# A change to a kernel

A Trainium2 kernel in Tile. Each change is traced through the code before it is run; then its result is given, and at the end why.

## The inputs

From the reference program:

~~~python
kernel_name = 'mk_macaron_d1_jaxref_r4_38c966'
~~~

The reference program's inputs, by name, type and shape:

~~~text
L0_attn_x: float32 [4, 512, 512]
L0_attn_w_in: float32 [2560, 512]
L0_attn_w_out: float32 [512, 512]
L0_ffn_switch_w: float32 [8, 262144]
L0_ffn_switch_b: float32 [8]
L0_ffn_w1: float32 [8, 32, 32]
L0_ffn_b1: float32 [8, 32]
L0_ffn_w2: float32 [8, 32, 32]
L0_ffn_b2: float32 [8, 32]
L0_ffn_w3: float32 [512, 512]
L0_ffn_b3: float32 [512]
~~~

## The kernel

This version passes the check below.

~~~python
from contextlib import ExitStack
import concourse.bass as bass
import concourse.tile as tile
from concourse import mybir
from concourse.masks import make_identity
from concourse._compat import with_exitstack
F32 = mybir.dt.float32
F32R = mybir.dt.float32r
I32 = mybir.dt.int32
AF = mybir.ActivationFunctionType
ALU = mybir.AluOpType
AX = mybir.AxisListType
P = 128
B, S, D = 4, 512, 512
H = 16
HD = D // H
DR = 16
E = 8
NST = S // P
NKC = D // P
CHUNK = 64
LN_EPS = 1e-5
RMS_EPS = 1.1920928955078125e-07
PMIN = 1e-6
RSQRT_SEED = float(0x5F3759DF)
NSET = 2
@with_exitstack
def kernel_body(
    ctx: ExitStack,
    tc: tile.TileContext,
    x: bass.AP,
    w_in: bass.AP,
    w_out: bass.AP,
    switch_w: bass.AP,
    switch_b: bass.AP,
    w1e: bass.AP,
    w2e: bass.AP,
    b12e: bass.AP,
    w3: bass.AP,
    b3: bass.AP,
    out: bass.AP,
):
    nc = tc.nc
    const = ctx.enter_context(tc.tile_pool(name="const", bufs=1))
    big = ctx.enter_context(tc.tile_pool(name="big", bufs=4))
    wts = ctx.enter_context(tc.tile_pool(name="wts", bufs=14))
    stg = ctx.enter_context(tc.tile_pool(name="stg", bufs=2))
    sp = ctx.enter_context(tc.tile_pool(name="sp", bufs=29))
    small = ctx.enter_context(tc.tile_pool(name="small", bufs=2))
    ps_mm = ctx.enter_context(tc.tile_pool(name="ps_mm", bufs=5, space=bass.MemoryType.PSUM))
    ps_aux = ctx.enter_context(tc.tile_pool(name="ps_aux", bufs=3, space=bass.MemoryType.PSUM))
    def mm_bank(name):
        return ps_mm.tile([P, 512], F32, tag="mm", name=name)
    def aux_bank(name):
        return ps_aux.tile([P, 512], F32, tag="aux", name=name)
    def slot(name, dtype=F32):
        return sp.tile([P, 512], dtype, tag="s", name=name)
    x_t = {}
    NPC = D // (2 * HD)
    def load_sw(stage, st):
        t = big.tile([P, NPC, E * 2 * HD], F32, tag="big", name=f"sw{stage}_{st}")
        for i in range(0, NPC, 2):
            nc.sync.dma_start(t[:, i : i + 2, :], switch_w[st, :, i : i + 2, :])
        return t.rearrange("p i (e d) -> p i e d", e=E)
    def load_x(st):
        for b in range(B):
            t = const.tile([P, D], F32, tag=f"x{st}_{b}", name=f"x{st}_{b}")
            nc.sync.dma_start(t, x[b, st * P : (st + 1) * P, :])
            x_t[b, st] = t
    sw1 = []
    for xs in ((0,), (1, 2), (3,), ()):
        for st in xs:
            load_x(st)
        sw1.append(load_sw(1, len(sw1)))
    swb = const.tile([P, E], F32, tag="swb", name="swb")
    nc.scalar.dma_start(swb, switch_b.partition_broadcast(P))
    hb3 = const.tile([P, D], F32, tag="hb3", name="hb3")
    nc.scalar.dma_start(hb3, b3.partition_broadcast(P))
    w1_t = const.tile([P, HD, E], F32, tag="w1_t", name="w1_t")
    w2_t = const.tile([P, HD, E], F32, tag="w2_t", name="w2_t")
    b12_t = const.tile([P, 2, E], F32, tag="b12_t", name="b12_t")
    for j in range(4):
        r = slice(j * HD, (j + 1) * HD)
        nc.scalar.dma_start(w1_t[r], w1e)
        nc.scalar.dma_start(w2_t[r], w2e)
        nc.scalar.dma_start(b12_t[r], b12e)
    ident = const.tile([P, P], F32, tag="ident", name="ident")
    make_identity(nc, ident)
    ones = const.tile([P, P], F32, tag="ones", name="ones")
    nc.gpsimd.memset(ones, 1.0)
    rms_eps = const.tile([P, 1], F32, tag="rms_eps", name="rms_eps")
    nc.gpsimd.memset(rms_eps, RMS_EPS)
    two = const.tile([P, 1], F32, tag="two", name="two")
    nc.gpsimd.memset(two, 2.0)
    lower = const.tile([P, E, E], F32, tag="lower", name="lower")
    nc.gpsimd.memset(lower, 1.0)
    nc.gpsimd.affine_select(
        out=lower,
        in_=lower,
        pattern=[[1, E], [-1, E]],
        compare_op=ALU.is_gt,
        fill=0.0,
        base=0,
        channel_multiplier=0,
    )
    diag = const.tile([P, DR], F32, tag="diag", name="diag")
    nc.vector.tensor_reduce(
        diag, ident.rearrange("p (j d i) -> p d j i", d=DR, i=2), AX.XY, ALU.add
    )
    head = const.tile([P, 4], F32, tag="head", name="head")
    nc.vector.tensor_reduce(head, ident.rearrange("p (j d) -> p j d", d=HD), AX.X, ALU.add)
    pair = const.tile([P, 2], F32, tag="pair", name="pair")
    nc.vector.tensor_add(pair, head[:, 0:2], head[:, 2:4])
    batch = {n: const.tile([P, n], F32, tag=f"batch{n}", name=f"batch{n}") for n in (2, 4)}
    rows = ident.rearrange("p (a d i) -> p a i d", a=2, i=2)
    for a in range(2):
        nc.vector.tensor_reduce(batch[4][:, 2 * a : 2 * a + 2], rows[:, a], AX.X, ALU.add)
    nc.vector.tensor_add(batch[2], batch[4][:, 0:2], batch[4][:, 2:4])
    hm = const.tile([P, 4, 8], F32, tag="hm", name="hm")
    nc.vector.tensor_scalar(
        hm, head.unsqueeze(2).to_broadcast([P, 4, 8]), 1.0 / HD, None, ALU.mult
    )
    spread = const.tile([P, B, 4, HD], F32R, tag="spread", name="spread")
    for b in range(B):
        nc.vector.tensor_copy(
            spread[:, b],
            ident[:, b * HD : (b + 1) * HD]
            .rearrange("p (j r) -> p j r", r=8)[:, :, 0:1]
            .to_broadcast([P, 4, HD]),
        )
    nc.gpsimd.tensor_scalar(hb3, hb3, 0.5, None, ALU.mult)
    bds = []
    for i in range(NSET):
        hi = const.tile([P, 2, P], F32R, tag=f"bdh{i}", name=f"bdh{i}")
        lo = const.tile([P, 2, P], F32R, tag=f"bdl{i}", name=f"bdl{i}")
        w2d = const.tile([P, 2, HD], F32, tag=f"bd2{i}", name=f"bd2{i}")
        for t in (hi, lo, w2d):
            nc.gpsimd.memset(t.bitcast(F32) if t.dtype == F32R else t, 0.0)
        bds.append((hi, lo, w2d))
    def split(src, hi, lo, lo_engine):
        nc.scalar.copy(hi, src)
        lo_engine.tensor_tensor(lo, src, hi, ALU.subtract)
    def load_split(src, name):
        f = stg.tile([P, 512], F32, tag="stg", name=f"{name}_f")
        nc.sync.dma_start(f, src)
        hi = wts.tile([P, 512], F32R, tag="w", name=f"{name}_h")
        lo = wts.tile([P, 512], F32R, tag="w", name=f"{name}_l")
        split(f, hi, lo, nc.gpsimd)
        return hi, lo
    def mm3(ps, a, b, first, last):
        (ah, al), (bh, bl) = a, b
        nc.tensor.matmul(ps, lhsT=ah, rhs=bh, start=first, stop=False)
        nc.tensor.matmul(ps, lhsT=ah, rhs=bl, start=False, stop=False)
        nc.tensor.matmul(ps, lhsT=al, rhs=bh, start=False, stop=last)
    class Norm:
        def __init__(self, srcs, name):
            self.srcs = srcs
            self.r, self.nb = layer_norm(srcs, name)
        def apply(self, i, out, cols=slice(None)):
            nc.scalar.activation(
                out,
                self.srcs[i][:, cols],
                AF.Identity,
                bias=self.nb[:, i : i + 1],
                scale=self.r[:, i : i + 1],
            )
    def layer_norm(srcs, name):
        mv = small.tile([P, 4, 2], F32, tag="mv", name=f"mv_{name}")
        for i, src in enumerate(srcs):
            stats = small.tile([P, nc.vector.BN_STATS_DIM], F32, tag="stats", name=f"st_{name}_{i}")
            nc.vector.bn_stats(stats, src)
            nc.vector.bn_aggr(mv[:, i, :], stats)
        v = small.tile([P, 4], F32, tag="ln_v", name=f"v_{name}")
        nc.vector.tensor_scalar(v, mv[:, :, 1], LN_EPS, None, ALU.add)
        r = small.tile([P, 4], F32, tag="ln_r", name=f"r_{name}")
        nc.vector.tensor_scalar(
            r.bitcast(I32), v.bitcast(I32), -0.5, RSQRT_SEED, ALU.mult, ALU.add
        )
        t = small.tile([P, 4], F32, tag="ln_t", name=f"t_{name}")
        for _ in range(3):
            nc.vector.tensor_mul(t, r, r)
            nc.vector.scalar_tensor_tensor(t, t, -0.5, v, ALU.mult, ALU.mult)
            nc.vector.scalar_tensor_tensor(r, t, 1.5, r, ALU.add, ALU.mult)
        nb = small.tile([P, 4], F32, tag="ln_n", name=f"n_{name}")
        nc.vector.scalar_tensor_tensor(nb, mv[:, :, 0], -1.0, r, ALU.mult, ALU.mult)
        return r, nb
    class Features:
        def __init__(self, xls, name, keep):
            self.xls, self.name, self.keep = xls, name, keep
            self.X = big.tile([P, 2, NKC, S], F32R, tag="big", name=f"X_{name}")
            self.kept = []
        def chunk(self, kc):
            tp = aux_bank(f"tp_{self.name}_{kc}")
            for st in range(NST):
                nc.tensor.transpose(
                    tp[:, st * P : (st + 1) * P], self.xls(st, kc), ident
                )
            split(tp, self.X[:, 0, kc, :], self.X[:, 1, kc, :], nc.vector)
            if self.keep:
                xf = slot(f"xf_{self.name}_{kc}")
                nc.scalar.copy(xf, tp)
                self.kept.append(xf)
        def part(self, kc):
            return self.X[:, 0, kc, :], self.X[:, 1, kc, :]
    class Router:
        def __init__(self, stage, bs):
            self.stage, self.bs = stage, bs
            self.acc = mm_bank(f"acc{stage}")
        def tokens(self, st, sw):
            pairs = self.bs[::2]
            ng = 4 // len(pairs)
            n = D // DR // ng
            for gg in range(n):
                for q in range(4):
                    g = gg * ng + q % ng
                    half, gh = divmod(g, D // DR // 2)
                    sub = D // DR // NPC
                    nc.tensor.matmul(
                        self.acc[q * HD : (q + 1) * HD, : E * DR],
                        lhsT=xp[pairs[q // ng], st, half][:, gh * HD : (gh + 1) * HD],
                        rhs=sw[:, g // sub, :, g % sub * DR : (g % sub + 1) * DR],
                        start=(st == 0 and gg == 0),
                        stop=(st == NST - 1 and gg == n - 1),
                    )
        def finish(self):
            return select(self.stage, self.bs, self.acc)
    def select(stage, bs, acc):
        nb = len(bs)
        block = batch[nb]
        picked = slot(f"picked{stage}")[:, : E * DR].rearrange("p (e d) -> p e d", d=DR)
        nc.vector.tensor_mul(
            picked,
            acc[:, : E * DR].rearrange("p (e d) -> p e d", d=DR),
            diag.unsqueeze(1).to_broadcast([P, E, DR]),
        )
        part = small.tile([P, E], F32, tag="part", name=f"part{stage}")
        nc.vector.tensor_reduce(part, picked, AX.X, ALU.add)
        partb = small.tile([P, nb, E], F32, tag="partb", name=f"partb{stage}")
        nc.vector.tensor_mul(
            partb,
            part.unsqueeze(1).to_broadcast([P, nb, E]),
            block.unsqueeze(2).to_broadcast([P, nb, E]),
        )
        lg = aux_bank(f"lg{stage}")
        nc.tensor.matmul(
            lg[:, : nb * E],
            lhsT=ones,
            rhs=partb.rearrange("p b e -> p (b e)"),
            start=True,
            stop=True,
        )
        probs = small.tile([P, nb, E], F32, tag="probs", name=f"probs{stage}")
        nc.vector.tensor_add(
            probs,
            lg[:, : nb * E].rearrange("p (b e) -> p b e", e=E),
            swb.unsqueeze(1).to_broadcast([P, nb, E]),
        )
        red = small.tile([P, nb], F32, tag="red", name=f"max{stage}")
        nc.vector.tensor_reduce(red, probs, AX.X, ALU.max)
        nc.vector.tensor_sub(probs, probs, red.unsqueeze(2).to_broadcast([P, nb, E]))
        nc.scalar.activation(probs, probs, AF.Exp)
        rsum = small.tile([P, nb], F32, tag="red", name=f"sum{stage}")
        nc.vector.tensor_reduce(rsum, probs, AX.X, ALU.add)
        nc.vector.reciprocal(rsum, rsum)
        nc.vector.tensor_mul(probs, probs, rsum.unsqueeze(2).to_broadcast([P, nb, E]))
        before = small.tile([P, nb, E, E], F32, tag="before", bufs=1, name=f"before{stage}")
        tied = small.tile([P, nb, E, E], F32, tag="tied", bufs=1, name=f"tied{stage}")
        rank = small.tile([P, nb, E], F32, tag="rank", name=f"rank{stage}")
        other = probs.unsqueeze(2).to_broadcast([P, nb, E, E])
        own = probs.unsqueeze(3).to_broadcast([P, nb, E, E])
        nc.vector.tensor_tensor(tied, other, own, ALU.is_equal)
        nc.vector.tensor_tensor(before, other, own, ALU.is_gt)
        nc.vector.tensor_mul(tied, tied, lower.unsqueeze(1).to_broadcast([P, nb, E, E]))
        nc.vector.tensor_add(before, before, tied)
        nc.vector.tensor_reduce(rank, before, AX.X, ALU.add)
        hot = small.tile([P, 2, nb, E], F32, tag="hot", name=f"hot{stage}")
        for k in range(2):
            nc.vector.tensor_scalar(hot[:, k], rank, float(k), None, ALU.is_equal)
        mix = small.tile([P, nb, 3, E], F32, tag="mix", name=f"mix{stage}")
        nc.vector.tensor_scalar(mix[:, :, 0], hot[:, 1], pair[:, 1:2], None, ALU.mult)
        nc.vector.scalar_tensor_tensor(
            mix[:, :, 0], hot[:, 0], pair[:, 0:1], mix[:, :, 0], ALU.mult, ALU.add
        )
        nc.vector.tensor_mul(mix[:, :, 1], mix[:, :, 0], probs)
        nc.vector.tensor_add(mix[:, :, 2], hot[:, 0], hot[:, 1])
        nc.vector.tensor_mul(mix[:, :, 2], mix[:, :, 2], probs)
        bprod = small.tile([P, nb, 2, E], F32, tag="bprod", name=f"bprod{stage}")
        nc.vector.tensor_mul(
            bprod, mix[:, :, 0::2, :], b12_t.unsqueeze(1).to_broadcast([P, nb, 2, E])
        )
        biases = small.tile([P, nb, 2], F32, tag="biases", name=f"biases{stage}")
        nc.vector.tensor_reduce(biases, bprod, AX.X, ALU.add)
        return {b: (hot[:, :, i], mix[:, i], biases[:, i]) for i, b in enumerate(bs)}
    nset = [0]
    def choose(stage, b, chosen):
        hot, mix, biases = chosen
        hi, lo, w2d = bds[nset[0] % NSET]
        nset[0] += 1
        prod = slot(f"prod{stage}_{b}").rearrange("p (k f e) -> p k f e", k=2, e=E)
        nc.vector.tensor_mul(
            prod,
            w1_t.unsqueeze(1).to_broadcast([P, 2, HD, E]),
            hot.unsqueeze(2).to_broadcast([P, 2, HD, E]),
        )
        sel = small.tile([P, 2 * HD], F32, tag="sel", name=f"sel{stage}_{b}")
        nc.vector.tensor_reduce(sel.rearrange("p (k f) -> p k f", k=2), prod, AX.X, ALU.add)
        prod2 = slot(f"prod2{stage}_{b}")[:, : HD * E].rearrange("p (f e) -> p f e", e=E)
        nc.vector.tensor_mul(
            prod2, w2_t, mix[:, 1].unsqueeze(1).to_broadcast([P, HD, E])
        )
        sel2 = small.tile([P, HD], F32, tag="sel2", name=f"sel2{stage}_{b}")
        nc.vector.tensor_reduce(sel2, prod2, AX.X, ALU.add)
        for j in range(4):
            r = slice(j * HD, (j + 1) * HD)
            cols = slice(j % 2 * 2 * HD, (j % 2 + 1) * 2 * HD)
            split(sel[r], hi[r, j // 2, cols], lo[r, j // 2, cols], nc.vector)
        for j in range(2):
            r = slice(j * 2 * HD, (j + 1) * 2 * HD)
            nc.gpsimd.tensor_copy(w2d[r, j, :], sel2[r])
        return hi, lo, w2d, biases
    def load_w3(stage):
        return [load_split(w3[kc], f"w3{stage}_{kc}") for kc in range(NKC)]
    class Ffn:
        def __init__(self, stage, b, xls, last):
            self.stage, self.b, self.last = stage, b, last
            self.feat = Features(xls, f"f{stage}_{b}", True)
            self.hs = {}
            self.oT = []
        def choose(self, chosen):
            self.hi, self.lo, self.w2d, self.biases = choose(self.stage, self.b, chosen)
        def hidden(self, hc):
            self.hs[hc] = []
            for u in range(2):
                n = f"{self.stage}_{self.b}_{hc}_{u}"
                ph = mm_bank(f"ph{n}")
                mm3(ph, (self.hi[:, u, :], self.lo[:, u, :]), self.feat.part(hc), True, True)
                h = wts.tile([P, 512], F32, tag="w", name=f"h{n}")
                nc.scalar.activation(h, ph, AF.Gelu, bias=self.biases[:, 0:1])
                self.hs[hc].append(h)
        def mixed(self, hc):
            n = f"{self.stage}_{self.b}_{hc}"
            po = mm_bank(f"po{n}")
            for u, h in enumerate(self.hs.pop(hc)):
                nc.tensor.matmul(
                    po[u * 2 * HD : (u + 1) * 2 * HD, :],
                    lhsT=self.w2d.rearrange("p h d -> p (h d)"),
                    rhs=h,
                    start=True,
                    stop=True,
                )
            o = self.feat.kept[hc]
            nc.vector.scalar_tensor_tensor(o, po, self.biases[:, 1:2], o, ALU.add, ALU.add)
            oh = slot(f"oh{n}", F32R)
            ol = slot(f"ol{n}", F32R)
            split(o, oh, ol, nc.vector)
            self.oT.append((oh, ol))
        def project(self, w3s, sts=range(NST)):
            b = self.b
            for st in sts:
                t = slice(st * P, (st + 1) * P)
                py = mm_bank(f"py{self.stage}_{b}_{st}")
                for kc in range(NKC):
                    oh, ol = self.oT[kc]
                    mm3(py, (oh[:, t], ol[:, t]), w3s[kc], kc == 0, kc == NKC - 1)
                xs = x_t[b, st]
                nc.vector.scalar_tensor_tensor(xs, py, 0.5, xs, ALU.mult, ALU.add)
                if self.last:
                    nc.sync.dma_start(out[b, t, :], xs)
    def add_b3(b, st):
        nc.gpsimd.tensor_add(x_t[b, st], x_t[b, st], hb3)
    start_t = const.tile([P, S], F32, tag="start", name="start_t")
    nc.gpsimd.memset(start_t, 0.0)
    def load_wi(c, which):
        return load_split(w_in[c, which], f"wi{c}_{which}")
    def proj(name, w, X):
        wh, wl = (t.rearrange("p (k m) -> p k m", k=NKC) for t in w)
        ps = mm_bank(name)
        for kc in range(NKC):
            mm3(
                ps,
                (wh[:, kc, :], wl[:, kc, :]),
                (X[:, 0, kc, :], X[:, 1, kc, :]),
                kc == 0,
                kc == NKC - 1,
            )
        return ps
    class Chunk:
        def __init__(self, c):
            self.c = c
            self.wq = load_wi(c, 0)
            self.qs, self.ys, self.ta, self.v, self.g = {}, {}, {}, {}, {}
        def q(self, b, X):
            c = self.c
            if b == 0:
                self.ms = aux_bank(f"ms{c}")
            pq = proj(f"pq_{c}_{b}", self.wq, X)
            q = slot(f"q_{c}_{b}")
            nc.scalar.copy(q, pq)
            sq = slot(f"sq_{c}_{b}")
            nc.scalar.activation(sq, pq, AF.Square)
            nc.tensor.matmul(
                self.ms[b * HD : (b + 1) * HD, :],
                lhsT=hm.rearrange("p j r -> p (j r)"),
                rhs=sq,
                start=True,
                stop=True,
            )
            self.qs[b] = q
        def norm(self):
            c = self.c
            rq = slot(f"rq_{c}")
            nc.scalar.activation(rq, self.ms, AF.Sqrt, bias=rms_eps)
            nc.vector.reciprocal(rq, rq)
            self.rh = slot(f"rh_{c}", F32R)
            self.rl = slot(f"rl_{c}", F32R)
            split(rq, self.rh, self.rl, nc.vector)
        def load(self):
            self.w = {i: load_wi(self.c, i) for i in (1, 3, 2, 4)}
            self.wo = load_split(w_out[self.c], f"wo{self.c}")
        def memory(self, b, X):
            self.keys(b, X)
            self.values(b, X)
            self.gates(b, X)
        def keys(self, b, X):
            n = f"{self.c}_{b}"
            pk = proj(f"pk_{n}", self.w[1], X)
            t = slot(f"t_{n}")
            nc.scalar.activation(t, pk, AF.Tanh)
            pa = proj(f"pa_{n}", self.w[3], X)
            a = slot(f"a_{n}")
            nc.scalar.activation(a, pa, AF.Sigmoid, bias=two)
            self.ta[b] = (t, a)
        def values(self, b, X):
            n = f"{self.c}_{b}"
            pv = proj(f"pv_{n}", self.w[2], X)
            v = slot(f"v_{n}")
            nc.scalar.copy(v, pv)
            self.v[b] = v
        def gates(self, b, X):
            n = f"{self.c}_{b}"
            v = self.v[b]
            rb = aux_bank(f"rb_{n}")
            lhsT = spread[:, b].rearrange("p j d -> p (j d)")
            nc.tensor.matmul(rb, lhsT=lhsT, rhs=self.rh, start=True, stop=False)
            nc.tensor.matmul(rb, lhsT=lhsT, rhs=self.rl, start=False, stop=True)
            q = self.qs[b]
            nc.vector.tensor_mul(q, rb, q)
            pg = proj(f"pg_{n}", self.w[4], X)
            gate = slot(f"g_{n}")
            nc.scalar.activation(gate, pg, AF.Sigmoid)
            nc.gpsimd.tensor_mul(q, q, gate)
            nc.scalar.activation(gate, pg, AF.Sigmoid, scale=-1.0)
            nc.gpsimd.tensor_mul(gate, gate, v)
            self.g[b] = gate
        def scan(self, b):
            n = f"{self.c}_{b}"
            t, a = self.ta.pop(b)
            v, q, gate = self.v.pop(b), self.qs.pop(b), self.g.pop(b)
            nc.vector.tensor_scalar(a, a, 0.9995, 0.6, ALU.min, ALU.max)
            nc.vector.tensor_copy(
                start_t.rearrange("p (n c) -> p n c", c=CHUNK)[:, :, 0:1],
                a.rearrange("p (n c) -> p n c", c=CHUNK)[:, :, 0:1],
            )
            prefix = slot(f"prefix_{n}")
            nc.vector.tensor_tensor_scan(prefix, a, start_t, 0.0, ALU.mult, ALU.max)
            nc.vector.scalar_tensor_tensor(t, t, 1.0 / PMIN, v, ALU.mult, ALU.mult)
            nc.vector.scalar_tensor_tensor(t, prefix, PMIN, t, ALU.min, ALU.mult)
            nc.vector.tensor_tensor_scan(t, a, t, 0.0, ALU.mult, ALU.add)
            nc.vector.tensor_mul(t, t, q)
            nc.vector.tensor_add(t, t, gate)
            yh = slot(f"yh_{n}", F32R)
            yl = slot(f"yl_{n}", F32R)
            split(t, yh, yl, nc.vector)
            self.ys[b] = (yh, yl)
        def output(self, b):
            yh, yl = self.ys.pop(b)
            for st in range(NST):
                r = slice(st * P, (st + 1) * P)
                pz = aux_bank(f"pz_{self.c}_{b}_{st}")
                mm3(pz, (yh[:, r], yl[:, r]), self.wo, True, True)
                xs = x_t[b, st]
                nc.vector.tensor_add(xs, pz, xs)
    xp = {}
    fs = {}
    def new_xp(stage, bp, st):
        for half in range(2):
            xp[bp, st, half] = slot(f"xp{stage}_{bp}_{st}_{half}")
    def apply_xp(norm, i, b, st):
        for half in range(2):
            cols = slice(half * (D // 2), (half + 1) * (D // 2))
            norm.apply(i, xp[b // 2 * 2, st, half][:, b % 2 :: 2], cols)
        add_b3(b, st)
    def new_ffn(stage, b):
        tiles = {(st, half): xp[b // 2 * 2, st, half] for st in range(NST) for half in range(2)}
        def cols(st, kc):
            return tiles[st, kc // 2][:, kc % 2 * 2 * P + b % 2 : (kc % 2 + 1) * 2 * P : 2]
        fs[stage, b] = Ffn(stage, b, cols, stage == 2)
    def norm_attention(b):
        norm = Norm([x_t[b, st] for st in range(NST)], f"a_{b}")
        xls = []
        for st in range(NST):
            xl = slot(f"xl_{b}_{st}")
            norm.apply(st, xl)
            xls.append(xl)
        return lambda st, kc: xls[st][:, kc * P : (kc + 1) * P]
    def norm_ffn2(b):
        norm = Norm([x_t[b, st] for st in range(NST)], f"r2_{b}")
        for st in range(NST):
            if b % 2 == 0:
                new_xp(2, b, st)
            apply_xp(norm, st, b, st)
    def features(stage, b):
        new_ffn(stage, b)
        for kc in range(NKC):
            fs[stage, b].feat.chunk(kc)
    r1 = Router("1", list(range(B)))
    for st in range(NST):
        norm = Norm([x_t[b, st] for b in range(B)], f"r1_{st}")
        for b in range(B):
            if b % 2 == 0:
                new_xp(1, b, st)
            apply_xp(norm, b, b, st)
    for st in range(NST):
        r1.tokens(st, sw1[st])
        if st and st < 3:
            features(1, st - 1)
    chosen = r1.finish()
    fs[1, 0].choose(chosen[0])
    features(1, 2)
    w3s = load_w3(1)
    c0 = Chunk(0)
    As = {}
    def ffn_units(stage, before, after):
        n = B * NKC
        for u in range(n + 2):
            b, hc = divmod(u, NKC)
            before(u)
            if u < n:
                fs[stage, b].hidden(hc)
            if u == 0:
                new_ffn(stage, 3)
            if u < NKC:
                fs[stage, 3].feat.chunk(hc)
            if 1 <= u <= n:
                fs[stage, (u - 1) // NKC].mixed((u - 1) % NKC)
            if hc == 1 and b + 1 < B:
                fs[stage, b + 1].choose(chosen[b + 1])
            if hc == 1 and b >= 1:
                fs[stage, b - 1].project(w3s)
            after(u)
    def before(u):
        b, hc = divmod(u - 8, NKC)
        if b >= 0:
            if hc == 0:
                As[b] = Features(axl[b], f"a_{b}", False)
            As[b].chunk(hc)
    axl = {}
    def after(u):
        b, hc = divmod(u - 5, NKC)
        if b >= 0 and hc == 0:
            axl[b] = norm_attention(b)
    ffn_units(1, before, after)
    c0.q(0, As[0].X)
    As[2].chunk(2)
    As[2].chunk(3)
    c0.q(1, As[1].X)
    c0.q(2, As[2].X)
    As[3] = Features(axl[3], "a_3", False)
    for kc in range(NKC):
        As[3].chunk(kc)
    c0.q(3, As[3].X)
    ch = c0
    for c in range(NKC - 1):
        ch.norm()
        ch.load()
        for b in range(B):
            ch.memory(b, As[b].X)
            if b:
                ch.output(b - 1)
            ch.scan(b)
        nxt = Chunk(c + 1)
        for b in range(B):
            nxt.q(b, As[b].X)
            if b == 1:
                ch.output(3)
        ch = nxt
    ch.norm()
    ch.load()
    r20 = Router("20", [0, 1])
    ch.memory(0, As[0].X)
    ch.scan(0)
    sw = [load_sw("20", 0)]
    ch.memory(1, As[1].X)
    sw.append(load_sw("20", 1))
    ch.output(0)
    norm_ffn2(0)
    ch.scan(1)
    ch.memory(2, As[2].X)
    sw.append(load_sw("20", 2))
    ch.output(1)
    norm_ffn2(1)
    ch.scan(2)
    w3s = load_w3(2)
    ch.keys(3, As[3].X)
    ch.values(3, As[3].X)
    for st in range(NST):
        if st == 3:
            sw.append(load_sw("20", 3))
        r20.tokens(st, sw[st])
    chosen = r20.finish()
    ch.gates(3, As[3].X)
    features(2, 0)
    features(2, 1)
    fs[2, 0].choose(chosen[0])
    ch.scan(3)
    ch.output(2)
    sw = [load_sw("22", st) for st in range(NST)]
    norm_ffn2(2)
    def hidden(u):
        fs[2, u // NKC].hidden(u % NKC)
    def mixed(u):
        fs[2, u // NKC].mixed(u % NKC)
    hidden(0)
    for u in range(1, 3):
        hidden(u)
        mixed(u - 1)
    fs[2, 1].choose(chosen[1])
    hidden(3)
    mixed(2)
    ch.output(3)
    norm_ffn2(3)
    for u in range(4, 6):
        hidden(u)
        mixed(u - 1)
    fs[2, 0].project(w3s)
    r22 = Router("22", [2, 3])
    for st in range(NST):
        r22.tokens(st, sw[st])
    chosen = r22.finish()
    for u in range(6, 8):
        hidden(u)
        mixed(u - 1)
    features(2, 2)
    mixed(7)
    fs[2, 2].choose(chosen[2])
    fs[2, 1].project(w3s)
    features(2, 3)
    fs[2, 3].choose(chosen[3])
    hidden(8)
    for u in range(9, B * NKC):
        hidden(u)
        mixed(u - 1)
        if u == 13:
            fs[2, 2].project(w3s)
    mixed(B * NKC - 1)
    fs[2, 3].project(w3s)
def kernel(
    L0_attn_x,
    L0_attn_w_in,
    L0_attn_w_out,
    L0_ffn_switch_w,
    L0_ffn_switch_b,
    L0_ffn_w1,
    L0_ffn_b1,
    L0_ffn_w2,
    L0_ffn_b2,
    L0_ffn_w3,
    L0_ffn_b3,
):
    import numpy as np
    import concourse.bacc as bacc
    from concourse.bass_utils import run_bass_kernel_spmd
    w_in = (
        np.asarray(L0_attn_w_in)
        .reshape(5, NKC, P, NKC, P)
        .transpose(1, 0, 4, 3, 2)
        .reshape(NKC, 5, P, D)
    )
    w_out = np.asarray(L0_attn_w_out).T.reshape(NKC, P, D)
    switch_w = (
        np.asarray(L0_ffn_switch_w)
        .reshape(E, NST, P, D // (2 * HD), 2 * HD)
        .transpose(1, 2, 3, 0, 4)
        .reshape(NST, P, D // (2 * HD), E * 2 * HD)
    )
    w1 = np.asarray(L0_ffn_w1).transpose(2, 1, 0)
    w2 = np.asarray(L0_ffn_w2).transpose(2, 1, 0)
    b12 = np.stack([np.asarray(L0_ffn_b1).T, np.asarray(L0_ffn_b2).T], axis=1)
    w3 = np.asarray(L0_ffn_w3).T.reshape(NKC, P, D)
    nc = bacc.Bacc("TRN2", target_bir_lowering=False, num_devices=1)
    arrays, args = {}, []
    for name, a in (
        ("x", L0_attn_x),
        ("w_in", w_in),
        ("w_out", w_out),
        ("switch_w", switch_w),
        ("switch_b", L0_ffn_switch_b),
        ("w1", w1),
        ("w2", w2),
        ("b12", b12),
        ("w3", w3),
        ("b3", L0_ffn_b3),
    ):
        a = np.ascontiguousarray(a)
        arrays[f"in_{name}"] = a
        args.append(
            nc.dram_tensor(f"in_{name}", a.shape, mybir.dt.from_np(a.dtype), kind="ExternalInput").ap()
        )
    args.append(nc.dram_tensor("out_0", (B, S, D), F32, kind="ExternalOutput").ap())
    with tile.TileContext(nc) as tc:
        kernel_body(tc, *args)
    r = run_bass_kernel_spmd(nc, [arrays], core_ids=[0])
    return r.results[0]["out_0"]
~~~

## The check

Each version is built for the chip and then run in the instruction-level simulator with its race detector on. The run must end, and the outputs must be finite and agree with the reference within bounds. A version can fail by a data race, a semaphore race, a deadlock, NaN or inf, wrong values, a read of memory that it has not written, or a refusal by the build. The simulator fills memory that was never written with NaN and refuses most reads of bytes that still belong to an earlier tile. Tile gives a tile its slot at its first write; tiles of one tag take their slots in the order in which the code first writes them, while other ready work may be reordered; a deadlock over slots is found when the kernel is built. The race detector takes semaphore waits and drains, with what follows from them, as order. Queue order serves between TensorE's matmuls and transposes, except in the row-tile case below; on another engine it does not order a compute instruction's write after an earlier compute instruction's read, whatever the distance. It also counts as data races, when nothing orders them, two engines on one PSUM bank and 32-partition quadrant, reads included; two matmuls from different row tiles of one tiling mode into one bank and quadrant; and two Pool instructions in which different Q7 cores both read or both write the same 16 partitions, the cores being counted from each operand's start partition. A wait on an engine's compute instruction covers its earlier compute instructions. Most reads of SBUF or PSUM bytes last written under another tensor's name are refused, padding included.

## Change 1, to the kernel above

~~~diff
--- before.py
+++ after.py
@@ -139,7 +139,7 @@
         bds.append((hi, lo, w2d))
     def split(src, hi, lo, lo_engine):
         nc.scalar.copy(hi, src)
-        lo_engine.tensor_tensor(lo, src, hi, ALU.subtract)
+        return lo_engine.tensor_tensor(lo, src, hi, ALU.subtract)
     def load_split(src, name):
         f = stg.tile([P, 512], F32, tag="stg", name=f"{name}_f")
         nc.sync.dma_start(f, src)
@@ -155,14 +155,16 @@
     class Norm:
         def __init__(self, srcs, name):
             self.srcs = srcs
-            self.r, self.nb = layer_norm(srcs, name)
+            self.r, self.nb, self.last = layer_norm(srcs, name)
         def apply(self, i, out, cols=slice(None)):
-            nc.scalar.activation(
-                out,
-                self.srcs[i][:, cols],
-                AF.Identity,
-                bias=self.nb[:, i : i + 1],
-                scale=self.r[:, i : i + 1],
+            tc.keep_in_program_order(
+                nc.scalar.activation(
+                    out,
+                    self.srcs[i][:, cols],
+                    AF.Identity,
+                    bias=self.nb[:, i : i + 1],
+                    scale=self.r[:, i : i + 1],
+                )
             )
     def layer_norm(srcs, name):
         mv = small.tile([P, 4, 2], F32, tag="mv", name=f"mv_{name}")
@@ -182,8 +184,8 @@
             nc.vector.scalar_tensor_tensor(t, t, -0.5, v, ALU.mult, ALU.mult)
             nc.vector.scalar_tensor_tensor(r, t, 1.5, r, ALU.add, ALU.mult)
         nb = small.tile([P, 4], F32, tag="ln_n", name=f"n_{name}")
-        nc.vector.scalar_tensor_tensor(nb, mv[:, :, 0], -1.0, r, ALU.mult, ALU.mult)
-        return r, nb
+        last = nc.vector.scalar_tensor_tensor(nb, mv[:, :, 0], -1.0, r, ALU.mult, ALU.mult)
+        return r, nb, last.ins
     class Features:
         def __init__(self, xls, name, keep):
             self.xls, self.name, self.keep = xls, name, keep
@@ -224,6 +226,9 @@
                     )
         def finish(self):
             return select(self.stage, self.bs, self.acc)
+    def load_table(func, src):
+        t = small.tile([P, 1], F32, tag="table", name=f"table_{func.name}")
+        tc.keep_in_program_order(nc.scalar.activation(t, src, func))
     def select(stage, bs, acc):
         nb = len(bs)
         block = batch[nb]
@@ -259,6 +264,8 @@
         nc.vector.tensor_reduce(red, probs, AX.X, ALU.max)
         nc.vector.tensor_sub(probs, probs, red.unsqueeze(2).to_broadcast([P, nb, E]))
         nc.scalar.activation(probs, probs, AF.Exp)
+        if stage == "1":
+            load_table(AF.Gelu, probs[:, 0, 0:1])
         rsum = small.tile([P, nb], F32, tag="red", name=f"sum{stage}")
         nc.vector.tensor_reduce(rsum, probs, AX.X, ALU.add)
         nc.vector.reciprocal(rsum, rsum)
@@ -313,11 +320,11 @@
         for j in range(4):
             r = slice(j * HD, (j + 1) * HD)
             cols = slice(j % 2 * 2 * HD, (j % 2 + 1) * 2 * HD)
-            split(sel[r], hi[r, j // 2, cols], lo[r, j // 2, cols], nc.vector)
+            last = split(sel[r], hi[r, j // 2, cols], lo[r, j // 2, cols], nc.vector)
         for j in range(2):
             r = slice(j * 2 * HD, (j + 1) * 2 * HD)
             nc.gpsimd.tensor_copy(w2d[r, j, :], sel2[r])
-        return hi, lo, w2d, biases
+        return hi, lo, w2d, biases, last.ins
     def load_w3(stage):
         return [load_split(w3[kc], f"w3{stage}_{kc}") for kc in range(NKC)]
     class Ffn:
@@ -327,7 +334,8 @@
             self.hs = {}
             self.oT = []
         def choose(self, chosen):
-            self.hi, self.lo, self.w2d, self.biases = choose(self.stage, self.b, chosen)
+            self.hi, self.lo, self.w2d, self.biases, last = choose(self.stage, self.b, chosen)
+            return last
         def hidden(self, hc):
             self.hs[hc] = []
             for u in range(2):
@@ -352,7 +360,7 @@
             nc.vector.scalar_tensor_tensor(o, po, self.biases[:, 1:2], o, ALU.add, ALU.add)
             oh = slot(f"oh{n}", F32R)
             ol = slot(f"ol{n}", F32R)
-            split(o, oh, ol, nc.vector)
+            split(o, oh, ol, nc.gpsimd)
             self.oT.append((oh, ol))
         def project(self, w3s, sts=range(NST)):
             b = self.b
@@ -509,6 +517,7 @@
             if b % 2 == 0:
                 new_xp(2, b, st)
             apply_xp(norm, st, b, st)
+        return norm.last
     def features(stage, b):
         new_ffn(stage, b)
         for kc in range(NKC):
@@ -520,13 +529,14 @@
             if b % 2 == 0:
                 new_xp(1, b, st)
             apply_xp(norm, b, b, st)
+    load_table(AF.Exp, two)
     for st in range(NST):
         r1.tokens(st, sw1[st])
         if st and st < 3:
             features(1, st - 1)
     chosen = r1.finish()
-    fs[1, 0].choose(chosen[0])
-    features(1, 2)
+    with tc.issue_after(fs[1, 0].choose(chosen[0])):
+        features(1, 2)
     w3s = load_w3(1)
     c0 = Chunk(0)
     As = {}
@@ -557,13 +567,14 @@
     axl = {}
     def after(u):
         b, hc = divmod(u - 5, NKC)
-        if b >= 0 and hc == 0:
+        if 0 <= b < 3 and hc == 0:
             axl[b] = norm_attention(b)
     ffn_units(1, before, after)
-    c0.q(0, As[0].X)
     As[2].chunk(2)
     As[2].chunk(3)
+    c0.q(0, As[0].X)
     c0.q(1, As[1].X)
+    axl[3] = norm_attention(3)
     c0.q(2, As[2].X)
     As[3] = Features(axl[3], "a_3", False)
     for kc in range(NKC):
@@ -598,8 +609,8 @@
     ch.memory(2, As[2].X)
     sw.append(load_sw("20", 2))
     ch.output(1)
-    norm_ffn2(1)
-    ch.scan(2)
+    with tc.issue_after(norm_ffn2(1)):
+        ch.scan(2)
     w3s = load_w3(2)
     ch.keys(3, As[3].X)
     ch.values(3, As[3].X)
@@ -610,28 +621,30 @@
     chosen = r20.finish()
     ch.gates(3, As[3].X)
     features(2, 0)
-    features(2, 1)
     fs[2, 0].choose(chosen[0])
+    ch.output(2)
     ch.scan(3)
-    ch.output(2)
     sw = [load_sw("22", st) for st in range(NST)]
-    norm_ffn2(2)
     def hidden(u):
         fs[2, u // NKC].hidden(u % NKC)
     def mixed(u):
         fs[2, u // NKC].mixed(u % NKC)
+    new_ffn(2, 1)
     hidden(0)
     for u in range(1, 3):
+        for kc in range(2 * u - 2, 2 * u):
+            fs[2, 1].feat.chunk(kc)
         hidden(u)
         mixed(u - 1)
-    fs[2, 1].choose(chosen[1])
+    ch.output(3)
     hidden(3)
     mixed(2)
-    ch.output(3)
-    norm_ffn2(3)
+    fs[2, 1].choose(chosen[1])
+    norm_ffn2(2)
     for u in range(4, 6):
         hidden(u)
         mixed(u - 1)
+    norm_ffn2(3)
     fs[2, 0].project(w3s)
     r22 = Router("22", [2, 3])
     for st in range(NST):
~~~

### Trace

1. The hunks in order.
 - `split` returns its subtract.
 - `Norm` keeps `last`, and its `activation` is wrapped in `tc.keep_in_program_order`; `layer_norm` returns `last.ins`.
 - `load_table` adds a `[P, 1]` tile, tag "table", in `small`; it is called after the Exp of stage "1" and before `r1.tokens`.
 - `choose` and `Ffn.choose` return the last instruction.
 - `mixed` gives the low half of `split` to GpSimd.
 - `norm_ffn2` returns `norm.last`.
 - `features(1, 2)` and `ch.scan(2)` go inside `tc.issue_after`.
 - `c0.q(0)` moves behind `As[2].chunk(3)`, and `norm_attention(3)` behind `c0.q(1)`.
 - In the tail, `features(2, 1)` is cut into chunks placed after the `sw22` loads; `output(2)`, `output(3)`, `choose(1)`, `norm_ffn2(2)` and `norm_ffn2(3)` move. Tags touched: "big" (4), "aux" (3), "mm" (5), "s" (29), "w" (14).

2. `load_table`: `two` is written by `nc.gpsimd.memset(two, 2.0)`, and `probs[:, 0, 0:1]` by the Exp just above. Both sources are `[P, 1]` in SBUF, and nothing reads the output. Growth is 2 small slots. No unwritten read arises.

3. GpSimd in `mixed`: `split(o, oh, ol, nc.gpsimd)` subtracts `oh` from `o`. Is either operand in PSUM? `o` is `feat.kept[hc]`, a `slot` in `sp`; `oh` and `ol` are slots too. The Trainium skill's PSUM page forbids GpSimd only PSUM operands, and `po` is read by VectorE alone. The operands are legal, and Tile tracks `oh` from ScalarE to GpSimd.

4. `issue_after`: could an edge close a cycle? `choose(1, 0)` needs `chosen` and the `bds` set, nothing from `features(1, 2)`. `norm_ffn2(1)` needs `x_t[1, st]` after `output(1)`; `scan(2)` feeds only `output(2)`. Both edges run forward. The exact scope of `keep_in_program_order` is not printed; the kept activations in code order do not by themselves oppose a data edge.

5. Middle hunk: As[2].X is first written at u=16. Its chunks 2 and 3 now precede `c0.q(0)`, whose `ms0` holds one aux bank until `norm`. `As[3]` chunks still have two aux banks. `project(1, 3)` falls at u=17 (b=4, hc=1), so `norm_attention(3)` after `q(1)` reads finished `x_t[3, st]`. "big" holds As0, As1, As2, and As3 takes the slot of `X_f1_3`, whose last reader is `hidden(3)` of that Ffn at u=15. This closes.

6. Tail, tag "big", four slots. Before it: As0..As3. `sw20_0`, `sw20_1`, `sw20_2` take the slots of As0, As1, As2 after each `memory`. `sw20_3` takes what `tokens(0)` frees. `features(2, 0)` writes `X_f2_0` into a slot freed by `tokens(1)` or another free one. After `gates(3)` and `tokens(3)`, only `X_f2_0` is still needed.

7. Next first writes in the changed code: `sw = [load_sw("22", st) for st in range(NST)]` writes `sw22_0`, `sw22_1`, `sw22_2`, `sw22_3`; then `new_ffn(2, 1)` calls `big.tile` without a write; then `fs[2, 1].feat.chunk(kc)` makes the first write of `X_f2_1`. So the order is X_f2_0, sw22_0, sw22_1, sw22_2, sw22_3, X_f2_1: six tiles for four slots. In the old code X_f2_1 stood second, ahead of every `sw22`.

8. Does `sw22_3` get a slot? X_f2_0, sw22_0, sw22_1, sw22_2 fill four. X_f2_0 is read by `hidden(0)` to `hidden(3)`, which use `fs[2, 0]` only. They need mm banks, tag "w" and `choose(0)`, none of which needs X_f2_1. Tag "w" has 8 for `w3s`, 2 for `wo`, and 4 left for two `h` pairs; each `mixed` frees a pair. `mixed(1)` can free `po` before its `oh` gets a slot. So `hidden(3)` can be reordered ahead, X_f2_0 is freed, and `sw22_3` is loaded.

9. Does X_f2_1 then get one? The four slots now hold sw22_0 to sw22_3. Their only readers are the `r22.tokens(st, sw[st])` matmuls, so the first release is after `r22.tokens(0)`. Can these run without X_f2_1? They read `xp[2, 0, half]`, since `Router("22", [2, 3])` has `pairs = [2]`. That tile interleaves b=2 and b=3 through `[:, b % 2 :: 2]`, so it needs `norm_ffn2(3)`.

10. `norm_ffn2(3)` builds statistics over `x_t[3, st]` for all four st, which `ch.output(3)` updates by `nc.vector.tensor_add(xs, pz, xs)`. `pz` comes from `aux_bank`, tag "aux", three slots. In code order the aux tiles are `tp_f2_1_0`, `tp_f2_1_1` (u=1), `tp_f2_1_2`, `tp_f2_1_3` (u=2), then the four `pz` of `output(3)`.

11. Could `pz` still get a bank? `tp_f2_1_0` to `tp_f2_1_2` are written by transposes of `xp` for pair 0, which is ready. Each bank is freed only once its `split` has run, and that starts with `nc.scalar.copy(hi, src)`, `hi` being `self.X[:, 0, kc, :]` of X_f2_1, which has no slot. All three banks stay held, `tp_f2_1_3` cannot begin, and every `pz` of `output(3)` must come after it.

12. The ring: X_f2_1 waits for a "big" slot from `r22.tokens(0)`; that waits for `norm_ffn2(3)`; that for `output(3)`; that for an aux bank behind the `tp_f2_1` tiles; those for the splits into X_f2_1. Is there another way out? The first-write order within a tag is fixed, so X_f2_1 cannot pass `sw22_3`, nor `pz` pass `tp_f2_1_3`. No edge leaves the ring.

13. Remaining places: tag "s" at the stall holds at most 8 `xp`, 4 + 3 `xf`, 2 for `oh0`/`ol0`, and `yh`/`yl` of b=3, 19 of 29, so no space fault comes earlier. `output(2)` before `scan(3)` depends on `scan(2)` only and is sound.

14. Weighing: no other hunk yields a race, a wrong operand or an unwritten read. The cycle over the "big" and "aux" slots holds on every schedule, as first-write order is fixed, and a slot deadlock is found while the kernel is built. The forecast is a deadlock at build.

Verdict before the run: it deadlocks (chance of passing: 4 in 100).

### Result

The version deadlocked.

~~~text
DeadlockException: Deadlock detected!
Tile tp_f2_1_3_4210 (needed by I-4211, InstMatmult from kernel.py::197) is waiting for a slot of tag 'aux' of pool 'ps_aux' (bufs=3); all of that tag's slots are held by tp_f2_1_0_4163, tp_f2_1_1_4172, tp_f2_1_2_4201.
Tile X_f2_1_4150 (needed by I-4168, InstTensorCopy from kernel.py::141) is waiting for a slot of tag 'big' of pool 'big' (bufs=4); all of that tag's slots are held by sw22_0_4130, sw22_1_4135, sw22_2_4140, sw22_3_4145.
If the tiles on a line above must be live at the same time, raise bufs= for their tag or give some of them another tag.
  line 723, in kernel: with tile.TileContext(nc) as tc:
~~~

## Trying a fix

Step 12 found this ring: `X_f2_1_4150` waits in "big" (bufs=4) behind `sw22_0_4130` to `sw22_3_4145`, while `tp_f2_1_3_4210` waits in "aux" (bufs=3). The repair must write X_f2_1 before the `sw22` tiles; moving their load keeps the chunks interleaved.

~~~diff
--- before.py
+++ after.py
@@ -625,5 +625,4 @@
     ch.output(2)
     ch.scan(3)
-    sw = [load_sw("22", st) for st in range(NST)]
     def hidden(u):
         fs[2, u // NKC].hidden(u % NKC)
@@ -637,4 +636,5 @@
         hidden(u)
         mixed(u - 1)
+    sw = [load_sw("22", st) for st in range(NST)]
     ch.output(3)
     hidden(3)
~~~

The first writes in "big" become X_f2_0, X_f2_1, sw22_0, sw22_1, sw22_2, sw22_3, the kernel's old order. `hidden(3)` frees a slot for sw22_2, and `r22.tokens(0)` one for sw22_3, so no wait closes a ring. Tag "s" stays near 22 of 29, and "w" at 14 of 14 with two `h` pairs. The remaining risk is a race that the build failure hid, such as one from the Pool subtracts in `mixed`; it looks smaller than the evidence for a pass. Chance of passing: 84 in 100.

The patched version passed the check.

The run confirms that the patched version builds and passes; it was not run on a chip. This cures the fault: it restores the old order of first writes in "big" and adds no explicit dependency. The word "must" in the plan is too strict. With `X_f2_1` first written after `sw22_2` but before `sw22_3`, the slot that `hidden(3)` frees would go to `X_f2_1`; that order was not run. It gives up the change's `sw22` loads ahead of the `X_f2_1` chunks; the remaining reordering stays. The other hunks, the Pool subtract in `mixed` included, passed the check together; no run tested one of them alone. The printed code shows no second place to mend.

## Why change 1 failed

The rule that decides the case comes from the stated check: tiles of one tag take their slots in the order in which the code first writes them. A tile whose first write comes late cannot pass the earlier ones, even when their readers wait for it in the end.

In the passing kernel `features(2, 1)` stood before the `sw22` loads. `X_f2_1` then had its slot before those loads could fill the tag, so each split could run and its "aux" bank could be released.

On a chip. The build stops while the instructions are being ordered, so no program exists and nothing reaches a chip.

The trace in hindsight. Steps 7 to 12 decided it, with step 12 closing the ring. Step 13's bound for tag "s" is loose: by the stall the four `xp` tiles of half 0 have had their last readers, the transposes into `tp_f2_1_0` and `tp_f2_1_1`. That leaves at most 4 + 4 + 3 + 2 + 2, or 15 of 29, so its conclusion that no space fault comes earlier stands. Step 1 is loose where it says that `choose` returns the last instruction: it returns the subtract of the last `split`, and two `nc.gpsimd.tensor_copy` calls follow it; the deadlock does not turn on this. The result bears out step 8: `X_f2_0` was indeed released and `sw22_3` got its slot. What `keep_in_program_order` covers, left open in step 4, plays no part in the message, and the patched version passes with those calls in place.

To carry over. When a tile's first write moves behind those of other tiles of the same tag, count the slots those tiles hold, and follow what their readers need: here it led through a second full tag back to the moved tile.
